# A change to a kernel

A Trainium2 kernel in Tile. Each change is traced through the code before it is run; then its result is given, and at the end why.

## The inputs

From the reference program:

~~~python
kernel_name = 'mk_adj_preln_d4_adj_256_4c0c42'
~~~

The reference program's inputs, by name, type and shape:

~~~text
x: float32 [32, 512, 256]
adj: int32 [512, 512]
L0_gnn_W: float32 [256, 256]
L0_gnn_a: float32 [512, 1]
L1_gnn_W: float32 [256, 256]
L1_gnn_a: float32 [512, 1]
L2_gnn_W: float32 [256, 256]
L2_gnn_a: float32 [4, 128]
L3_gnn_mlp1_w: float32 [256, 512]
L3_gnn_mlp1_b: float32 [512]
L3_gnn_mlp2_w: float32 [512, 256]
L3_gnn_mlp2_b: float32 [256]
L3_gnn_W_fc: float32 [512, 512]
L3_gnn_a_fc: float32 [1024, 1]
L3_gnn_W_hand: float32 [256, 256]
L3_gnn_a_hand: float32 [512, 1]
~~~

## The kernel

This version passes the check below.

~~~python
from contextlib import ExitStack
import concourse.bass as bass
import concourse.tile as tile
from concourse import mybir
from concourse.masks import make_identity
from concourse._compat import with_exitstack
FP = mybir.dt.float32
BF = mybir.dt.bfloat16
I32 = mybir.dt.int32
AF = mybir.ActivationFunctionType
OP = mybir.AluOpType
AX = mybir.AxisListType
EPS = 1.0e-5
P = 128
LIMIT = 2.0e17
NEG = -(2.0 ** 100)
@with_exitstack
def fast(ctx, tc, flag, x, adj, w0, a0, w1, a1, w2, a2, mlp1_w, mlp1_b, mlp2_w, mlp2_b,
         w_fc, a_fc, w_hand, a_hand, out):
    nc = tc.nc
    B, N, F = x.shape
    NT = N // P
    KF = F // P
    H = mlp1_w.shape[1]
    KH = H // P
    NH = a2.shape[0]
    D = F // NH
    NS = 4
    LEAD = 20
    const = ctx.enter_context(tc.tile_pool(name="const", bufs=1))
    work = ctx.enter_context(tc.tile_pool(name="work", bufs=2))
    psum = ctx.enter_context(tc.tile_pool(name="psum", bufs=1, space=bass.MemoryType.PSUM))
    def bank():
        return psum.tile([P, N], FP, tag="b", name="b", bufs=8)
    ident = const.tile([P, P], FP, name="ident")
    make_identity(nc, ident)
    neg_half = const.tile([P, NT], FP, name="neg_half")
    nc.vector.memset(neg_half, -0.5)
    minus1 = const.tile([P, 1], FP, name="minus1")
    nc.vector.memset(minus1, -1.0)
    seen = const.tile([P, 5 * B], FP, name="seen")
    def load_x(b):
        t = work.tile([P, NT, F], FP, tag="x", name="x", bufs=NS + 1)
        nc.sync.dma_start(t, x[b].rearrange("(t p) f -> p t f", p=P))
        return t
    xts = {b: load_x(b) for b in range(NS)}
    def load_a(a, alpha, name):
        ft = a.shape[0] // (2 * P)
        t = const.tile([P, ft, 3], FP, name=name)
        for s, c in ((0, 2), (1, 0)):
            nc.sync.dma_start(
                t[:, :, c:c + 1],
                a[s * ft * P:(s + 1) * ft * P, :].rearrange("(t p) o -> p t o", p=P),
            )
        nc.vector.tensor_scalar_mul(t[:, :, 1:2], t[:, :, 0:1], alpha - 1.0)
        nc.vector.tensor_scalar_mul(t[:, :, 2:3], t[:, :, 2:3], 1.0 - alpha)
        return t
    def project(dst, block, kt, a_cols):
        ft, n = a_cols.shape[1], a_cols.shape[2]
        for k in range(kt):
            p = bank()
            for f in range(ft):
                nc.tensor.transpose(p[:, f * P:(f + 1) * P], block(k, f), ident)
            wT = work.tile([P, N], FP, tag="y", name="wT", bufs=8)
            nc.scalar.copy(wT[:, :ft * P], p[:, :ft * P])
            q = bank()
            for f in range(ft):
                nc.tensor.matmul(
                    q[:, :n], wT[:, f * P:(f + 1) * P], a_cols[:, f, :], start=(f == 0), stop=(f == ft - 1)
                )
            d = dst(k)
            nc.vector.tensor_copy(d, q[:, :n] if len(d.shape) == 2 else q[:, :n].rearrange("p (h c) -> p h c", c=3))
    def load_w(w, a, alpha, name):
        kt, cols = w.shape[0] // P, w.shape[1]
        t = const.tile([P, kt, cols + 3], FP, name=name)
        wr = w.rearrange("(k p) f -> p k f", p=P)
        for c in range(0, cols, F):
            nc.sync.dma_start(t[:, :, c + (3 if c else 0):c + (3 if c else 0) + F], wr[:, :, c:c + F])
        a_cols = load_a(a, alpha, name + "a")
        def block(k, f):
            c = f * P + (3 if f * P >= F else 0)
            return t[:, k, c:c + P]
        project(lambda k: t[:, k, F:F + 3], block, kt, a_cols)
        return t
    W0 = load_w(w0, a0, 0.2, "W0")
    adj_sb = work.tile([P, NT, N], I32, tag="w", name="adj", bufs=5)
    nc.sync.dma_start(adj_sb, adj.rearrange("(t p) j -> p t j", p=P))
    pos = work.tile([P, NT, N], FP, tag="w", name="pos", bufs=5)
    nc.vector.tensor_scalar(pos, adj_sb, 0.0, None, op0=OP.is_gt)
    own = work.tile([P, NT, N], FP, tag="w", name="own", bufs=5)
    nc.gpsimd.affine_select(
        out=own, in_=pos, pattern=[[P, NT], [-1, N]], base=0, channel_multiplier=1,
        compare_op=OP.not_equal, fill=1.0,
    )
    maskT = const.tile([P, NT, N], BF, name="maskT")
    for j in range(NT):
        p = bank()
        for t in range(NT):
            nc.tensor.transpose(p[:, t * P:(t + 1) * P], own[:, t, j * P:(j + 1) * P], ident)
        nc.scalar.copy(maskT[:, j, :], p)
    differ = const.tile([P, 2], FP, name="differ")
    nc.vector.tensor_tensor(own, own, pos, op=OP.subtract)
    nc.vector.tensor_reduce(differ[:, 0:1], own, AX.XY, OP.max)
    nc.vector.tensor_scalar(own, adj_sb, 0.0, None, op0=OP.not_equal)
    nc.vector.tensor_tensor(own, own, pos, op=OP.subtract)
    nc.vector.tensor_reduce(differ[:, 1:2], own, AX.XY, OP.max)
    W1 = load_w(w1, a1, 0.01, "W1")
    CH = D + 3
    W2 = const.tile([P, KF, NH, CH], FP, name="W2")
    raw2 = work.tile([P, KF, F], FP, tag="y2", name="raw2", bufs=4)
    nc.sync.dma_start(raw2, w2.rearrange("(k p) f -> p k f", p=P))
    nc.vector.tensor_copy(W2[:, :, :, :D], raw2.rearrange("p k (h d) -> p k h d", d=D))
    A2 = const.tile([P, KF, NH * 3], FP, name="A2")
    nc.vector.memset(A2, 0.0)
    for h in range(NH):
        t, r = divmod(h * D, P)
        for s, c in ((0, 2), (1, 0)):
            nc.sync.dma_start(
                A2[r:r + D, t, h * 3 + c:h * 3 + c + 1],
                a2[h:h + 1, s * D:(s + 1) * D].rearrange("o d -> d o"),
            )
    A2v = A2.rearrange("p k (h c) -> p (k h) c", c=3)
    nc.vector.tensor_scalar_mul(A2v[:, :, 1:2], A2v[:, :, 0:1], -0.8)
    nc.vector.tensor_scalar_mul(A2v[:, :, 2:3], A2v[:, :, 2:3], 0.8)
    project(lambda k: W2[:, k, :, D:], lambda k, f: raw2[:, k, f * P:(f + 1) * P], KF, A2)
    WM1 = const.tile([P, KF, H], FP, name="WM1")
    nc.sync.dma_start(WM1, mlp1_w.rearrange("(k p) f -> p k f", p=P))
    WFC = load_w(w_fc, a_fc, 0.2, "WFC")
    WM2 = const.tile([P, KH, F], FP, name="WM2")
    nc.sync.dma_start(WM2, mlp2_w.rearrange("(k p) f -> p k f", p=P))
    WHA = load_w(w_hand, a_hand, 0.2, "WHA")
    b1 = const.tile([P, KH], FP, name="bias1")
    b2 = const.tile([P, KF], FP, name="bias2")
    with nc.allow_non_contiguous_dma(reason="bias vectors onto partitions"):
        nc.sync.dma_start(b1, mlp1_b.rearrange("(t p) -> p t", p=P))
        nc.sync.dma_start(b2, mlp2_b.rearrange("(t p) -> p t", p=P))
    def small(shape, name):
        return work.tile([P] + shape, FP, tag=name, name=name, bufs=2 * NS)
    def norm_t(xt):
        st = small([NT, 6], "st")
        mv = small([NT, 2], "mv")
        for t in range(NT):
            nc.vector.bn_stats(st[:, t, :], xt[:, t, :])
            nc.vector.bn_aggr(mv[:, t, :], st[:, t, :])
        rs = small([NT], "rs")
        nc.gpsimd.tensor_scalar_add(rs, mv[:, :, 1], EPS)
        nc.gpsimd.tensor_tensor(rs, rs, neg_half, OP.pow)
        yield
        xn = work.tile([P, NT, F], FP, tag="xn", name="xn", bufs=3)
        for t in range(NT):
            nc.vector.tensor_scalar(
                xn[:, t, :], xt[:, t, :], mv[:, t, 0:1], rs[:, t:t + 1], op0=OP.subtract, op1=OP.mult
            )
        yield
        hT = work.tile([P, KF, N], FP, tag="hT", name="hT", bufs=3)
        for k in range(KF):
            p = bank()
            for t in range(NT):
                nc.tensor.transpose(p[:, t * P:(t + 1) * P], xn[:, t, k * P:(k + 1) * P], ident)
            nc.scalar.activation(hT[:, k, :], p, AF.Relu)
        yield
        return hT
    noted = iter(range(5 * B))
    def note(e):
        c = next(noted)
        nc.vector.tensor_reduce(seen[:, c:c + 1], e, AX.XY, OP.max)
    def values(hT, w):
        v = work.tile([P, NT, F + 3], FP, tag="v", name="v", bufs=3)
        for t in range(NT):
            ps = bank()
            for k in range(KF):
                nc.tensor.matmul(
                    ps[:, :F + 3], hT[:, k, t * P:(t + 1) * P], w[:, k, :], start=(k == 0), stop=(k == KF - 1)
                )
            nc.scalar.activation(v[:, t, F:], ps[:, F:F + 3], AF.Exp)
            pj = v[:, t, F:F + 1]
            nc.scalar.activation(v[:, t, :F], ps[:, :F], AF.Copy, scale=pj)
            if t % 2:
                yield
        note(v[:, :, F:])
        return v
    def linear_t(inT, w, bias, name):
        kt, ft = inT.shape[1], w.shape[2] // P
        o = work.tile([P, ft, N], FP, tag=name, name=name, bufs=2)
        for f in range(ft):
            p = bank()
            for k in range(kt):
                nc.tensor.matmul(p, w[:, k, f * P:(f + 1) * P], inT[:, k, :], start=(k == 0), stop=(k == kt - 1))
            nc.scalar.activation(o[:, f, :], p, AF.Relu, bias=bias[:, f:f + 1])
            yield
        return o
    def weights(r_col, t_col, masked=True):
        r = bank()
        for t in range(NT):
            nc.tensor.transpose(r[:, t * P:(t + 1) * P], r_col(t).to_broadcast([P, P]), ident)
        wt = work.tile([P, NT, N], FP, tag="w", name="w", bufs=5)
        for j in range(NT):
            if masked:
                nc.vector.scalar_tensor_tensor(
                    wt[:, j, :], r, t_col(j), maskT[:, j, :], op0=OP.max, op1=OP.mult
                )
            else:
                nc.vector.tensor_scalar(wt[:, j, :], r, t_col(j), None, op0=OP.max)
        return wt
    def pair():
        return work.tile([P, 2, F], FP, tag="y", name="y", bufs=8)
    def aggregate(p, wt, t, rhs):
        for j in range(NT):
            nc.tensor.matmul(p, wt[:, j, t * P:(t + 1) * P], rhs(j), start=(j == 0), stop=(j == NT - 1))
    def reciprocal(den):
        r = small([1], "rden") if len(den.shape) == 2 else small([NH, 1], "rden4")
        nc.vector.reciprocal(r, den)
        return r
    def plain(hT, w):
        v = yield from values(hT, w)
        wt = weights(lambda t: v[:, t, F + 2:F + 3], lambda j: v[:, j, F + 1:F + 2])
        yield
        return v, wt
    def averages(v, wt, t):
        p = bank()
        aggregate(p[:, :F + 1], wt, t, lambda j: v[:, j, :F + 1])
        return p[:, :F], reciprocal(p[:, F:F + 1])
    def add_elu(xr, r, q):
        nc.vector.scalar_tensor_tensor(r, q, 1.0, r, op0=OP.min, op1=OP.add)
        nc.vector.scalar_tensor_tensor(xr, r, -1.0, xr, op0=OP.add, op1=OP.add)
    def elu2_plus1(r, q):
        nc.vector.tensor_scalar_min(q, q, 1.0)
        nc.scalar.activation(q, q, AF.Exp, bias=minus1)
        nc.gpsimd.tensor_tensor(r, r, q, op=OP.add)
    def layer0(xt):
        v, wt = yield from plain((yield from norm_t(xt)), W0)
        for t0 in range(0, NT, 2):
            r, q = pair(), pair()
            for i in range(2):
                p, rd = averages(v, wt, t0 + i)
                nc.scalar.activation(q[:, i, :], p, AF.Exp, scale=rd)
                nc.scalar.activation(r[:, i, :], p, AF.Relu, scale=rd)
            add_elu(xt[:, t0:t0 + 2, :], r, q)
            yield
    def layer1(xt):
        v, wt = yield from plain((yield from norm_t(xt)), W1)
        for t0 in range(0, NT, 2):
            r = pair()
            for i in range(2):
                p, rd = averages(v, wt, t0 + i)
                nc.scalar.activation(r[:, i, :], p, AF.Relu, scale=rd)
            xr = xt[:, t0:t0 + 2, :]
            nc.gpsimd.tensor_tensor(xr, xr, r, op=OP.add)
            yield
    def layer2(xt):
        hT = yield from norm_t(xt)
        v = work.tile([P, NT, NH, CH], FP, tag="v2", name="v2", bufs=2)
        for t in range(NT):
            ps = bank()
            for k in range(KF):
                nc.tensor.matmul(
                    ps[:, :NH * CH], hT[:, k, t * P:(t + 1) * P], W2[:, k, :, :], start=(k == 0), stop=(k == KF - 1)
                )
            pv = ps[:, :NH * CH].rearrange("p (h c) -> p h c", c=CH)
            nc.scalar.activation(v[:, t, :, D:], pv[:, :, D:], AF.Exp)
            nc.vector.tensor_tensor(
                v[:, t, :, :D], pv[:, :, :D], v[:, t, :, D:D + 1].to_broadcast([P, NH, D]), op=OP.mult
            )
            if t % 2:
                yield
        note(v.rearrange("p t h c -> p (t h) c")[:, :, D:])
        ys = [pair(), pair()]
        for h in range(NH):
            wt = weights(lambda t: v[:, t, h, D + 2:D + 3], lambda j: v[:, j, h, D + 1:D + 2])
            yield
            p = bank()
            for t in range(NT):
                aggregate(p[:, t * (D + 1):(t + 1) * (D + 1)], wt, t, lambda j: v[:, j, h, :D + 1])
            pv = p[:, :NT * (D + 1)].rearrange("p (t c) -> p t c", c=D + 1)
            r = reciprocal(pv[:, :, D:])
            for i in range(2):
                nc.vector.tensor_tensor(
                    ys[i][:, :, h * D:(h + 1) * D], pv[:, 2 * i:2 * i + 2, :D],
                    r[:, 2 * i:2 * i + 2, :].to_broadcast([P, 2, D]), op=OP.mult
                )
            yield
        for i in range(2):
            y, q = ys[i], pair()
            nc.scalar.activation(q, y, AF.Exp)
            nc.scalar.activation(y, y, AF.Relu)
            add_elu(xt[:, 2 * i:2 * i + 2, :], y, q)
        yield
    def layer3(xt):
        oT = yield from linear_t((yield from norm_t(xt)), WM1, b1, "oT")
        v = work.tile([P, NT, H + 3], FP, tag="v3", name="v3", bufs=2)
        for t in range(NT):
            ps = [bank(), bank()]
            for c, n in ((0, F + 3), (1, F)):
                for k in range(KH):
                    nc.tensor.matmul(
                        ps[c][:, :n], oT[:, k, t * P:(t + 1) * P], WFC[:, k, c * (F + 3):c * (F + 3) + n],
                        start=(k == 0), stop=(k == KH - 1),
                    )
            nc.scalar.activation(v[:, t, F:F + 3], ps[0][:, F:F + 3], AF.Exp)
            pj = v[:, t, F:F + 1]
            for c in range(2):
                nc.scalar.activation(
                    v[:, t, c * (F + 3):c * (F + 3) + F], ps[c][:, :F], AF.Copy, scale=pj
                )
            yield
        note(v[:, :, F:F + 3])
        wt = weights(lambda t: v[:, t, F + 2:F + 3], lambda j: v[:, j, F + 1:F + 2], masked=False)
        yield
        ys = []
        for t in range(NT):
            y, q = pair(), pair()
            for c, n in ((0, F + 1), (1, F)):
                ps = bank()
                aggregate(ps[:, :n], wt, t, lambda j: v[:, j, c * (F + 3):c * (F + 3) + n])
                if c == 0:
                    rd = reciprocal(ps[:, F:F + 1])
                nc.scalar.activation(q[:, c, :], ps[:, :F], AF.Exp, scale=rd)
                nc.scalar.activation(y[:, c, :], ps[:, :F], AF.Relu, scale=rd)
            elu2_plus1(y, q)
            ys.append(y)
            yield
        for f in range(KH):
            p = bank()
            for t in range(NT):
                nc.tensor.transpose(
                    p[:, t * P:(t + 1) * P], ys[t].rearrange("p a f -> p (a f)")[:, f * P:(f + 1) * P], ident
                )
            nc.vector.scalar_tensor_tensor(oT[:, f, :], p, -1.0, oT[:, f, :], op0=OP.add, op1=OP.add)
            if f % 2:
                yield
        rT = yield from linear_t(oT, WM2, b2, "rT")
        v, wt = yield from plain(rT, WHA)
        for t0 in range(0, NT, 2):
            y, q = pair(), pair()
            for i in range(2):
                p, rd = averages(v, wt, t0 + i)
                nc.scalar.activation(q[:, i, :], p, AF.Exp, scale=rd)
                nc.scalar.activation(y[:, i, :], p, AF.Relu, scale=rd)
            elu2_plus1(y, q)
            p = bank()
            for i in range(2):
                for k in range(KF):
                    nc.tensor.transpose(
                        p[:, (i * KF + k) * P:(i * KF + k + 1) * P], rT[:, k, (t0 + i) * P:(t0 + i + 1) * P], ident
                    )
            yf = y.rearrange("p a f -> p (a f)")
            nc.vector.scalar_tensor_tensor(yf, p, -1.0, yf, op0=OP.add, op1=OP.add)
            nc.scalar.activation(y, y, AF.Relu)
            xr = xt[:, t0:t0 + 2, :]
            nc.gpsimd.tensor_tensor(xr, xr, y, op=OP.add)
            yield
    def batch(b):
        xt = xts.pop(b)
        for layer in (layer0, layer1, layer2, layer3):
            if layer is layer3 and b + NS < B:
                xts[b + NS] = load_x(b + NS)
            yield from layer(xt)
        nc.sync.dma_start(out[b].rearrange("(t p) f -> p t f", p=P), xt)
    def stream(first):
        for b in range(first, B, NS):
            yield from batch(b)
    live = []
    for i in range(NS):
        live.append(stream(i))
        if i + 1 < NS:
            for _ in range(LEAD):
                for g in live:
                    next(g)
    while live:
        for g in list(live):
            if next(g, live) is live:
                live.remove(g)
    worst = const.tile([P, 3], FP, name="worst")
    nc.vector.tensor_reduce(worst[:, 0:1], seen, AX.X, OP.max)
    nc.vector.tensor_scalar(worst[:, 0:1], worst[:, 0:1], LIMIT, None, op0=OP.is_gt)
    nc.vector.tensor_copy(worst[:, 1:3], differ)
    bad = const.tile([P, 1], FP, name="bad")
    nc.vector.tensor_reduce(bad, worst, AX.X, OP.max)
    p = bank()
    nc.tensor.transpose(p[:1, :P], bad, ident)
    one = const.tile([1, 1], FP, name="one")
    nc.vector.tensor_reduce(one, p[:1, :P], AX.X, OP.max)
    nc.vector.tensor_scalar(flag, one, 0.5, None, op0=OP.is_gt)
@with_exitstack
def general(
    ctx: ExitStack,
    tc: tile.TileContext,
    x: bass.AP,
    adj: bass.AP,
    w0: bass.AP,
    a0: bass.AP,
    w1: bass.AP,
    a1: bass.AP,
    w2: bass.AP,
    a2: bass.AP,
    mlp1_w: bass.AP,
    mlp1_b: bass.AP,
    mlp2_w: bass.AP,
    mlp2_b: bass.AP,
    w_fc: bass.AP,
    a_fc: bass.AP,
    w_hand: bass.AP,
    a_hand: bass.AP,
    out: bass.AP,
):
    nc = tc.nc
    B, N, F = x.shape
    P = 128
    NT = N // P
    KF = F // P
    H = mlp1_w.shape[1]
    KH = H // P
    NH = a2.shape[0]
    D = F // NH
    NS = 1
    const = ctx.enter_context(tc.tile_pool(name="const", bufs=1))
    work = ctx.enter_context(tc.tile_pool(name="work", bufs=2))
    psum = ctx.enter_context(tc.tile_pool(name="psum", bufs=1, space=bass.MemoryType.PSUM))
    def bank_tr():
        return psum.tile([P, NT, P], FP, tag="tr", name="tr", bufs=4)
    def bank_mm():
        return psum.tile([P, N], FP, tag="mm", name="mm", bufs=2)
    def bank_av():
        return psum.tile([P, N], FP, tag="av", name="av", bufs=2)
    ident = const.tile([P, P], FP, name="ident")
    make_identity(nc, ident)
    neg_half = const.tile([P, NT], FP, name="neg_half")
    nc.vector.memset(neg_half, -0.5)
    minus1 = const.tile([P, 1], FP, name="minus1")
    nc.vector.memset(minus1, -1.0)
    adj_sb = work.tile([P, NT, N], I32, tag="u", name="adj", bufs=4)
    nc.sync.dma_start(adj_sb, adj.rearrange("(t p) j -> p t j", p=P))
    m_pos = const.tile([P, NT, N], BF, name="m_pos")
    nc.vector.tensor_scalar(m_pos, adj_sb, 0.0, NEG, op0=OP.is_le, op1=OP.mult)
    m_nz = const.tile([P, NT, N], BF, name="m_nz")
    nc.vector.tensor_scalar(m_nz, adj_sb, 0.0, NEG, op0=OP.is_equal, op1=OP.mult)
    m_self = const.tile([P, NT, N], BF, name="m_self")
    nc.gpsimd.affine_select(
        out=m_self, in_=m_pos, pattern=[[P, NT], [-1, N]], base=0, channel_multiplier=1,
        compare_op=OP.not_equal, fill=0.0,
    )
    row_nz = const.tile([P, NT], FP, name="row_nz")
    nc.vector.tensor_reduce(row_nz, m_nz, AX.X, OP.max)
    nc.vector.tensor_scalar(row_nz, row_nz, -0.5, None, op0=OP.is_gt)
    def load_w(w, name, extra):
        kt, cols = w.shape[0] // P, w.shape[1]
        t = const.tile([P, kt, cols + extra], FP, name=name)
        nc.sync.dma_start(t[:, :, :cols], w.rearrange("(k p) f -> p k f", p=P))
        return t
    def project(dst, wt, a_cols, cols):
        kt, ft, n = wt.shape[1], cols // P, dst.shape[2]
        for k in range(kt):
            p = bank_tr()
            for f in range(ft):
                nc.tensor.transpose(p[:, f, :], wt[:, k, f * P:(f + 1) * P], ident)
            wT = work.tile([P, NT, P], FP, tag="e", name="wT", bufs=4)
            nc.scalar.copy(wT[:, :ft, :], p[:, :ft, :])
            q = bank_mm()
            for f in range(ft):
                nc.tensor.matmul(q[:, :n], wT[:, f, :], a_cols[:, f, :], start=(f == 0), stop=(f == ft - 1))
            nc.vector.tensor_copy(dst[:, k, :], q[:, :n])
    def load_a(a, name):
        ft = a.shape[0] // (2 * P)
        t = const.tile([P, ft, 2], FP, name=name)
        for s in range(2):
            nc.sync.dma_start(
                t[:, :, s:s + 1],
                a[s * ft * P:(s + 1) * ft * P, :].rearrange("(t p) o -> p t o", p=P),
            )
        return t
    W0 = load_w(w0, "W0", 2)
    project(W0[:, :, F:], W0, load_a(a0, "A0"), F)
    W1 = load_w(w1, "W1", 2)
    project(W1[:, :, F:], W1, load_a(a1, "A1"), F)
    W2 = load_w(w2, "W2", 2 * NH)
    A2 = const.tile([P, KF, 2 * NH], FP, name="A2")
    nc.vector.memset(A2, 0.0)
    for h in range(NH):
        t, r = divmod(h * D, P)
        for s in range(2):
            nc.sync.dma_start(
                A2[r:r + D, t, s * NH + h:s * NH + h + 1],
                a2[h:h + 1, s * D:(s + 1) * D].rearrange("o d -> d o"),
            )
    project(W2[:, :, F:], W2, A2, F)
    WM1 = load_w(mlp1_w, "WM1", 0)
    WFC = load_w(w_fc, "WFC", 2)
    project(WFC[:, :, H:], WFC, load_a(a_fc, "AFC"), H)
    WM2 = load_w(mlp2_w, "WM2", 0)
    WHA = load_w(w_hand, "WHA", 2)
    project(WHA[:, :, F:], WHA, load_a(a_hand, "AHA"), F)
    b1 = const.tile([P, KH], FP, name="b1")
    b2 = const.tile([P, KF], FP, name="b2")
    with nc.allow_non_contiguous_dma(reason="bias vectors onto partitions"):
        nc.sync.dma_start(b1, mlp1_b.rearrange("(t p) -> p t", p=P))
        nc.sync.dma_start(b2, mlp2_b.rearrange("(t p) -> p t", p=P))
    def small(shape, name):
        return work.tile([P] + shape, FP, tag=name, name=name, bufs=4)
    def norm_t(xt):
        st = small([NT, 6], "st")
        mv = small([NT, 2], "mv")
        for t in range(NT):
            nc.vector.bn_stats(st[:, t, :], xt[:, t, :])
            nc.vector.bn_aggr(mv[:, t, :], st[:, t, :])
        ve = small([NT], "ve")
        nc.gpsimd.tensor_scalar_add(ve, mv[:, :, 1], EPS)
        rs = small([NT], "rs")
        nc.gpsimd.tensor_tensor(rs, ve, neg_half, OP.pow)
        yield
        xn = work.tile([P, NT, F], FP, tag="xn", name="xn")
        for t in range(NT):
            nc.vector.tensor_scalar(
                xn[:, t, :], xt[:, t, :], mv[:, t, 0:1], rs[:, t:t + 1], op0=OP.subtract, op1=OP.mult
            )
        hT = work.tile([P, KF, N], FP, tag="hT", name="hT")
        for k in range(KF):
            p = bank_tr()
            for t in range(NT):
                nc.tensor.transpose(p[:, t, :], xn[:, t, k * P:(k + 1) * P], ident)
            nc.scalar.activation(hT[:, k, :], p.rearrange("p t i -> p (t i)"), AF.Relu)
        yield
        return hT
    def linear(inT, w, cols):
        kt = inT.shape[1]
        hs = work.tile([P, NT, cols], FP, tag="hs", name="hs", bufs=NS)
        for t in range(NT):
            n = min(cols, N)
            p = bank_mm()
            for k in range(kt):
                nc.tensor.matmul(
                    p[:, :n], inT[:, k, t * P:(t + 1) * P], w[:, k, :n], start=(k == 0), stop=(k == kt - 1)
                )
            if t % 2 == 0:
                nc.scalar.copy(hs[:, t, :n], p[:, :n])
            else:
                nc.vector.tensor_copy(hs[:, t, :n], p[:, :n])
            yield
        if cols > N:
            r = cols - N
            p = bank_mm()
            for t in range(NT):
                for k in range(kt):
                    nc.tensor.matmul(
                        p[:, t * r:(t + 1) * r], inT[:, k, t * P:(t + 1) * P], w[:, k, N:],
                        start=(k == 0), stop=(k == kt - 1),
                    )
            nc.vector.tensor_copy(hs[:, :, N:], p[:, :NT * r].rearrange("p (t r) -> p t r", r=r))
        return hs
    def linear_t(inT, w, bias, name):
        kt, ft = inT.shape[1], w.shape[2] // P
        o = work.tile([P, ft, N], FP, tag=name, name=name, bufs=2)
        for f in range(ft):
            p = bank_mm()
            for k in range(kt):
                nc.tensor.matmul(p, w[:, k, f * P:(f + 1) * P], inT[:, k, :], start=(k == 0), stop=(k == kt - 1))
            nc.scalar.activation(o[:, f, :], p, AF.Relu, bias=bias[:, f:f + 1])
            yield
        return o
    def logits(hs, i_col, j_col, alpha, mask):
        s_i = hs[:, :, i_col]
        p = bank_tr()
        for t in range(NT):
            nc.tensor.transpose(p[:, t, :], hs[:, t, j_col:j_col + 1].to_broadcast([P, P]), ident)
        sj = work.tile([P, N], FP, tag="sj", name="sj", bufs=3)
        nc.scalar.copy(sj, p.rearrange("p t i -> p (t i)"))
        yield
        asi = small([NT], "asi")
        nc.vector.tensor_scalar_mul(asi, s_i, alpha)
        nz = small([NT], "nz")
        nm = small([NT], "nm")
        if mask is None:
            mx = small([1], "mx1")
            nc.vector.tensor_reduce(mx, sj, AX.X, OP.max)
            nc.vector.tensor_scalar(nz, s_i, mx, -1.0, op0=OP.add, op1=OP.mult)
            rows = [sj] * NT
            u = work.tile([P, NT, N], FP, tag="u", name="w", bufs=4)
        else:
            u = work.tile([P, NT, N], FP, tag="u", name="u", bufs=4)
            for t in range(NT):
                nc.gpsimd.tensor_add(u[:, t, :], sj, mask[:, t, :])
            mx = small([NT], "mx")
            nc.vector.tensor_reduce(mx, u, AX.X, OP.max)
            nc.vector.scalar_tensor_tensor(nz, mx, -1.0, s_i, op0=OP.mult, op1=OP.subtract)
            rows = [u[:, t, :] for t in range(NT)]
        nc.vector.scalar_tensor_tensor(nm, nz, alpha, nz, op0=OP.mult, op1=OP.min)
        yield
        return rows, u, asi, nm
    def weights(hs, i_col, alpha, rows, w, asi, nm):
        den = small([NT], "den")
        for t in range(NT):
            e = work.tile([P, N], FP, tag="e", name="e", bufs=4)
            nc.scalar.activation(e, rows[t], AF.Identity, bias=asi[:, t:t + 1], scale=alpha)
            nc.vector.scalar_tensor_tensor(e, rows[t], hs[:, t, i_col:i_col + 1], e, op0=OP.add, op1=OP.max)
            nc.scalar.activation(w[:, t, :], e, AF.Exp, bias=nm[:, t:t + 1], accum_out=den[:, t:t + 1])
            if t % 2:
                yield
        rden = small([NT], "rden")
        nc.vector.reciprocal(rden, den)
        wT = work.tile([P, NT, N], FP, tag="wT", name="wT")
        for j in range(NT):
            p = bank_tr()
            for t in range(NT):
                nc.tensor.transpose(p[:, t, :], w[:, t, j * P:(j + 1) * P], ident)
            src = p.rearrange("p t i -> p (t i)")
            if j % 2 == 0:
                nc.vector.tensor_copy(wT[:, j, :], src)
            else:
                nc.scalar.copy(wT[:, j, :], src)
            if j % 2:
                yield
        return wT, rden
    def attention(hs, i_col, j_col, alpha, mask):
        lg = yield from logits(hs, i_col, j_col, alpha, mask)
        return (yield from weights(hs, i_col, alpha, *lg))
    def aggregate(p, wT, hs, t, c0, c1):
        for j in range(NT):
            nc.tensor.matmul(
                p, wT[:, j, t * P:(t + 1) * P], hs[:, j, c0:c1], start=(j == 0), stop=(j == NT - 1)
            )
    def ytile():
        return work.tile([P, N], FP, tag="y", name="y", bufs=8)
    def etile():
        return work.tile([P, N], FP, tag="el", name="el", bufs=3)
    def elu_plus1(y, twice):
        q = etile()
        nc.vector.tensor_scalar_min(q, y, 0.0)
        nc.scalar.activation(q, q, AF.Exp)
        if twice:
            nc.scalar.activation(q, q, AF.Exp, bias=minus1)
        nc.vector.scalar_tensor_tensor(y, y, 0.0, q, op0=OP.max, op1=OP.add)
    TP = N // F
    def averages(wT, rden, hs, t0):
        p = bank_av()
        for i in range(TP):
            aggregate(p[:, i * F:(i + 1) * F], wT, hs, t0 + i, 0, F)
        y = ytile()
        for i in range(TP):
            s = rden[:, t0 + i:t0 + i + 1]
            nc.vector.tensor_scalar_mul(y[:, i * F:(i + 1) * F], p[:, i * F:(i + 1) * F], s)
        return y
    def rows_of(xt, t0):
        return xt[:, t0:t0 + TP, :].rearrange("p t f -> p (t f)")
    def layer0(xt):
        hs = yield from linear((yield from norm_t(xt)), W0, F + 2)
        wT, rden = yield from attention(hs, F, F + 1, 0.2, m_self)
        for t0 in range(0, NT, TP):
            y = averages(wT, rden, hs, t0)
            elu_plus1(y, False)
            xr = rows_of(xt, t0)
            nc.vector.scalar_tensor_tensor(xr, y, -1.0, xr, op0=OP.add, op1=OP.add)
            yield
    def layer1(xt):
        hs = yield from linear((yield from norm_t(xt)), W1, F + 2)
        wT, rden = yield from attention(hs, F, F + 1, 0.01, m_nz)
        for t0 in range(0, NT, TP):
            y = averages(wT, rden, hs, t0)
            xr = rows_of(xt, t0)
            nc.vector.scalar_tensor_tensor(xr, y, 0.0, xr, op0=OP.max, op1=OP.add)
            yield
    def layer2(xt):
        hs = yield from linear((yield from norm_t(xt)), W2, F + 2 * NH)
        ys = [ytile() for _ in range(0, NT, TP)]
        ahead = yield from logits(hs, F, F + NH, 0.2, m_nz)
        for h in range(NH):
            lg = ahead
            if h + 1 < NH:
                ahead = yield from logits(hs, F + h + 1, F + NH + h + 1, 0.2, m_nz)
            wT, rden = yield from weights(hs, F + h, 0.2, *lg)
            rz = small([NT], "rz")
            nc.vector.tensor_mul(rz, rden, row_nz)
            p = bank_av()
            for t in range(NT):
                aggregate(p[:, t * D:(t + 1) * D], wT, hs, t, h * D, (h + 1) * D)
            for i, y in enumerate(ys):
                t0 = i * TP
                nc.vector.tensor_mul(
                    y.rearrange("p (t f) -> p t f", f=F)[:, :, h * D:(h + 1) * D],
                    p[:, t0 * D:(t0 + TP) * D].rearrange("p (t d) -> p t d", d=D),
                    rz[:, t0:t0 + TP].unsqueeze(2).to_broadcast([P, TP, D]),
                )
            yield
        for i, y in enumerate(ys):
            elu_plus1(y, False)
            xr = rows_of(xt, i * TP)
            nc.vector.scalar_tensor_tensor(xr, y, -1.0, xr, op0=OP.add, op1=OP.add)
            yield
    def layer3(xt):
        oT = yield from linear_t((yield from norm_t(xt)), WM1, b1, "oT")
        hs = yield from linear(oT, WFC, H + 2)
        wT, rden = yield from attention(hs, H, H + 1, 0.2, None)
        ys = []
        for t in range(NT):
            p = bank_av()
            aggregate(p, wT, hs, t, 0, H)
            y = ytile()
            nc.vector.tensor_scalar_mul(y, p, rden[:, t:t + 1])
            elu_plus1(y, True)
            ys.append(y)
            yield
        for f in range(KH):
            p = bank_tr()
            for t in range(NT):
                nc.tensor.transpose(p[:, t, :], ys[t][:, f * P:(f + 1) * P], ident)
            nc.vector.scalar_tensor_tensor(
                oT[:, f, :], p.rearrange("p t i -> p (t i)"), -1.0, oT[:, f, :], op0=OP.add, op1=OP.add
            )
        yield
        rT = yield from linear_t(oT, WM2, b2, "rT")
        hs = yield from linear(rT, WHA, F + 2)
        wT, rden = yield from attention(hs, F, F + 1, 0.2, m_pos)
        for t0 in range(0, NT, TP):
            y = averages(wT, rden, hs, t0)
            elu_plus1(y, True)
            p = bank_tr()
            pf = p.rearrange("p t i -> p (t i)")
            for i in range(TP):
                for k in range(KF):
                    nc.tensor.transpose(
                        p[:, i * KF + k, :], rT[:, k, (t0 + i) * P:(t0 + i + 1) * P], ident
                    )
            nc.vector.scalar_tensor_tensor(y, pf, -1.0, y, op0=OP.add, op1=OP.add)
            xr = rows_of(xt, t0)
            nc.vector.scalar_tensor_tensor(xr, y, 0.0, xr, op0=OP.max, op1=OP.add)
            yield
    with tc.For_i(0, B, 1) as b:
        xt = work.tile([P, NT, F], FP, tag="x", name="x", bufs=1)
        nc.sync.dma_start(xt, x[bass.ds(b, 1)].rearrange("b (t p) f -> p (b t) f", p=P))
        for layer in (layer0, layer1, layer2, layer3):
            for _ in layer(xt):
                pass
        nc.sync.dma_start(out[bass.ds(b, 1)].rearrange("b (t p) f -> p (b t) f", p=P), xt)
@with_exitstack
def kernel_body(ctx: ExitStack, tc: tile.TileContext, *args):
    nc = tc.nc
    keep = ctx.enter_context(tc.tile_pool(name="keep", bufs=1))
    flag = keep.tile([1, 1], I32, name="flag")
    fast(tc, flag, *args)
    bad = nc.values_load(flag[0:1, 0:1], min_val=0, max_val=1)
    with tc.If(bad > 0):
        general(tc, *args)
_INS = [
    "x", "adj", "L0_gnn_W", "L0_gnn_a", "L1_gnn_W", "L1_gnn_a", "L2_gnn_W", "L2_gnn_a",
    "L3_gnn_mlp1_w", "L3_gnn_mlp1_b", "L3_gnn_mlp2_w", "L3_gnn_mlp2_b",
    "L3_gnn_W_fc", "L3_gnn_a_fc", "L3_gnn_W_hand", "L3_gnn_a_hand",
]
def kernel(**inputs):
    import numpy as _np
    import concourse.bacc as _bacc
    from concourse.bass_utils import run_bass_kernel_spmd as _run
    nc = _bacc.Bacc("TRN2", target_bir_lowering=False, num_devices=1)
    arrays, args = {}, []
    for name in _INS:
        a = _np.ascontiguousarray(inputs[name])
        arrays[f"in_{name}_dram"] = a
        args.append(
            nc.dram_tensor(f"in_{name}_dram", a.shape, mybir.dt.from_np(a.dtype), kind="ExternalInput").ap()
        )
    args.append(nc.dram_tensor("out_0_dram", arrays["in_x_dram"].shape, FP, kind="ExternalOutput").ap())
    with tile.TileContext(nc) as tc:
        kernel_body(tc, *args)
    r = _run(nc, [arrays], core_ids=[0])
    return r.results[0]["out_0_dram"]
~~~

## The check

Each version is built for the chip and then run in the instruction-level simulator with its race detector on. The run must end, and the outputs must be finite and agree with the reference within bounds. A version can fail by a data race, a semaphore race, a deadlock, NaN or inf, wrong values, a read of memory that it has not written, or a refusal by the build. The simulator fills memory that was never written with NaN and refuses most reads of bytes that still belong to an earlier tile. Tile gives a tile its slot at its first write; tiles of one tag take their slots in the order in which the code first writes them, while other ready work may be reordered; a deadlock over slots is found when the kernel is built.

## Change 1, to the kernel above

~~~diff
--- before.py
+++ after.py
@@ -30,6 +30,7 @@
     const = ctx.enter_context(tc.tile_pool(name="const", bufs=1))
     work = ctx.enter_context(tc.tile_pool(name="work", bufs=2))
     psum = ctx.enter_context(tc.tile_pool(name="psum", bufs=1, space=bass.MemoryType.PSUM))
+    dram = ctx.enter_context(tc.tile_pool(name="dram", bufs=1, space=bass.MemoryType.DRAM))
     def bank():
         return psum.tile([P, N], FP, tag="b", name="b", bufs=8)
     ident = const.tile([P, P], FP, name="ident")
@@ -83,11 +84,11 @@
         project(lambda k: t[:, k, F:F + 3], block, kt, a_cols)
         return t
     W0 = load_w(w0, a0, 0.2, "W0")
-    adj_sb = work.tile([P, NT, N], I32, tag="w", name="adj", bufs=5)
+    adj_sb = work.tile([P, NT, N], I32, tag="w", name="adj", bufs=4)
     nc.sync.dma_start(adj_sb, adj.rearrange("(t p) j -> p t j", p=P))
-    pos = work.tile([P, NT, N], FP, tag="w", name="pos", bufs=5)
+    pos = work.tile([P, NT, N], FP, tag="w", name="pos", bufs=4)
     nc.vector.tensor_scalar(pos, adj_sb, 0.0, None, op0=OP.is_gt)
-    own = work.tile([P, NT, N], FP, tag="w", name="own", bufs=5)
+    own = work.tile([P, NT, N], FP, tag="w", name="own", bufs=4)
     nc.gpsimd.affine_select(
         out=own, in_=pos, pattern=[[P, NT], [-1, N]], base=0, channel_multiplier=1,
         compare_op=OP.not_equal, fill=1.0,
@@ -107,7 +108,7 @@
     W1 = load_w(w1, a1, 0.01, "W1")
     CH = D + 3
     W2 = const.tile([P, KF, NH, CH], FP, name="W2")
-    raw2 = work.tile([P, KF, F], FP, tag="y2", name="raw2", bufs=4)
+    raw2 = work.tile([P, KF, F], FP, tag="hT", name="raw2", bufs=3)
     nc.sync.dma_start(raw2, w2.rearrange("(k p) f -> p k f", p=P))
     nc.vector.tensor_copy(W2[:, :, :, :D], raw2.rearrange("p k (h d) -> p k h d", d=D))
     A2 = const.tile([P, KF, NH * 3], FP, name="A2")
@@ -189,11 +190,17 @@
             nc.scalar.activation(o[:, f, :], p, AF.Relu, bias=bias[:, f:f + 1])
             yield
         return o
-    def weights(r_col, t_col, masked=True):
-        r = bank()
-        for t in range(NT):
-            nc.tensor.transpose(r[:, t * P:(t + 1) * P], r_col(t).to_broadcast([P, P]), ident)
-        wt = work.tile([P, NT, N], FP, tag="w", name="w", bufs=5)
+    def spread(cols):
+        n = cols.shape[1]
+        row = dram.tile([n, NT, P], FP, tag=f"row{n}", name=f"row{n}", bufs=NS)
+        with nc.allow_non_contiguous_dma(reason="a column into a row"):
+            for h in range(n):
+                nc.sync.dma_start(row[h].rearrange("t p -> p t"), cols[:, h, :])
+        return row
+    def weights(row, t_col, masked=True):
+        r = work.tile([P, N], FP, tag="r", name="r", bufs=6)
+        nc.sync.dma_start(r, row.rearrange("t p -> (t p)").partition_broadcast(P))
+        wt = work.tile([P, NT, N], FP, tag="w", name="w", bufs=4)
         for j in range(NT):
             if masked:
                 nc.vector.scalar_tensor_tensor(
@@ -202,8 +209,8 @@
             else:
                 nc.vector.tensor_scalar(wt[:, j, :], r, t_col(j), None, op0=OP.max)
         return wt
-    def pair():
-        return work.tile([P, 2, F], FP, tag="y", name="y", bufs=8)
+    def pair(tag="y"):
+        return work.tile([P, 2, F], FP, tag=tag, name=tag, bufs=8 if tag == "y" else 3)
     def aggregate(p, wt, t, rhs):
         for j in range(NT):
             nc.tensor.matmul(p, wt[:, j, t * P:(t + 1) * P], rhs(j), start=(j == 0), stop=(j == NT - 1))
@@ -213,7 +220,9 @@
         return r
     def plain(hT, w):
         v = yield from values(hT, w)
-        wt = weights(lambda t: v[:, t, F + 2:F + 3], lambda j: v[:, j, F + 1:F + 2])
+        r = spread(v[:, :, F + 2:F + 3].rearrange("p t o -> p o t"))
+        yield
+        wt = weights(r[0], lambda j: v[:, j, F + 1:F + 2])
         yield
         return v, wt
     def averages(v, wt, t):
@@ -230,7 +239,7 @@
     def layer0(xt):
         v, wt = yield from plain((yield from norm_t(xt)), W0)
         for t0 in range(0, NT, 2):
-            r, q = pair(), pair()
+            r, q = pair(), pair("q")
             for i in range(2):
                 p, rd = averages(v, wt, t0 + i)
                 nc.scalar.activation(q[:, i, :], p, AF.Exp, scale=rd)
@@ -264,9 +273,11 @@
             if t % 2:
                 yield
         note(v.rearrange("p t h c -> p (t h) c")[:, :, D:])
+        rows = spread(v[:, :, :, D + 2].rearrange("p t h -> p h t"))
+        yield
         ys = [pair(), pair()]
         for h in range(NH):
-            wt = weights(lambda t: v[:, t, h, D + 2:D + 3], lambda j: v[:, j, h, D + 1:D + 2])
+            wt = weights(rows[h], lambda j: v[:, j, h, D + 1:D + 2])
             yield
             p = bank()
             for t in range(NT):
@@ -280,7 +291,7 @@
                 )
             yield
         for i in range(2):
-            y, q = ys[i], pair()
+            y, q = ys[i], pair("q")
             nc.scalar.activation(q, y, AF.Exp)
             nc.scalar.activation(y, y, AF.Relu)
             add_elu(xt[:, 2 * i:2 * i + 2, :], y, q)
@@ -304,11 +315,13 @@
                 )
             yield
         note(v[:, :, F:F + 3])
-        wt = weights(lambda t: v[:, t, F + 2:F + 3], lambda j: v[:, j, F + 1:F + 2], masked=False)
+        r = spread(v[:, :, F + 2:F + 3].rearrange("p t o -> p o t"))
+        yield
+        wt = weights(r[0], lambda j: v[:, j, F + 1:F + 2], masked=False)
         yield
         ys = []
         for t in range(NT):
-            y, q = pair(), pair()
+            y, q = pair(), pair("q")
             for c, n in ((0, F + 1), (1, F)):
                 ps = bank()
                 aggregate(ps[:, :n], wt, t, lambda j: v[:, j, c * (F + 3):c * (F + 3) + n])
@@ -331,7 +344,7 @@
         rT = yield from linear_t(oT, WM2, b2, "rT")
         v, wt = yield from plain(rT, WHA)
         for t0 in range(0, NT, 2):
-            y, q = pair(), pair()
+            y, q = pair(), pair("q")
             for i in range(2):
                 p, rd = averages(v, wt, t0 + i)
                 nc.scalar.activation(q[:, i, :], p, AF.Exp, scale=rd)
~~~

### Trace

1. Hunks in order.
 - A DRAM pool `dram` is added, bufs=1.
 - `adj`, `pos` and `own` (tag "w") go from bufs 5 to 4.
 - `raw2` moves from tag "y2" (4) to tag "hT" (3).
 - `spread` is new: DRAM tiles `row1`/`row4`, bufs=NS=4, written by sync DMAs. `weights` loads tile `r` (SBUF tag "r", 6 slots) by broadcast DMA instead of transposing into a PSUM bank. "w" has 4 slots.
 - `pair(tag)`: "y" keeps 8, "q" has 3.
 - `plain`, `layer2` and `layer3` call `spread` and gain a `yield` each.
 - `q` in layers 0, 2, 3 and the hand part comes from tag "q".

2. Shapes. A bank `[P, N]` FP is 2 KiB, so N=512, NT=4. `TP = N // F` and the layer3 pair views give F=256, KF=2, H=512, KH=4. `small([NH, 1], "rden4")` receives a `[P, NT, 1]` reciprocal, so NH=4, D=64, CH=67.

3. Is there space? Before, in bytes per partition: x 20480, y 16384, w 40960, y2 8192, xn 12288, hT 12288, v 12480, v2 8576, oT 16384, rT 8192, v3 16512, smalls 1792, sum 174528. Constants come to about 30592 with B=32, so about 205120 in all. Change: -8192 (w), -8192 (y2), +12288 (r), +6144 (q) = +2048, about 207168. The Trainium skill puts usable SBUF near 208 KiB = 212992. About 6 KiB remains; it fits.

4. Are the new operands legal and written? `spread` writes `row[h]` viewed (t p) as "p t" from `cols[:, h, :]`, `[128, 4]`; for `plain`, `cols` is `v[:, :, F+2:F+3]` as p o t, n=1. The Exp in `values` wrote column F+2 for all four t. The load reads `row` as (t p), 512 floats, broadcast to 128 partitions: value i sits at column i, as the removed transposes gave. A source may repeat in a DMA. The column write and row read go through one DRAM tile, whose dependency Tile tracks. In layer2 `v[:, :, :, D + 2]` gives p h t, n=4, and `rows[h]` picks the head. Values and order close.

5. `raw2` in tag "hT": 2048 bytes in a 4096-byte slot, last read in `project` before any `hT` is written. Closed.

6. Do the added yields move the streams? Yields per layer after the change: `norm_t` 3, `values` 2, spread 1, weights 1, averages 2: layer0 = layer1 = 9. Layer2: 3+2+1+8+1 = 15. Layer3: 3+4+4+1+1+4+2+2+(2+1+1)+2 = 27. Batch total 60 (before: 8+8+14+25 = 55). `LEAD` remains 20, so stream 3 starts 60 steps behind stream 0. Before, that put it 5 steps behind stream 0's phase; now stream 3's batch 3 and stream 0's batch 4 run in the same phase. The old warmup took 60 `next(g)` on a 55-yield batch without a default, so stream 0 had a batch 4: B>4.

7. Live tiles per tag, phases p, p-20, p-40, p. "hT" is live in segments 3-5, 12-14, 21-23, 36-40: at most 3 of 3. "v" in 4-9, 13-18, 55-60: at most 3 of 3. "v2" 22-32: 2 of 2. "oT" 37-54: 2 of 2. "v3" 41-50: 2 of 2. "rT" 53-60: 2 of 2. "w": one per stream, 4 of 4. "r" is used up within a segment. These close.

8. Tag "x", 5 slots: with streams 0 and 3 both loading at segment 34, more than five tiles are requested. Loads are in order of use (b6, b8, b7, b9), each is needed only after a previous batch's out DMA, and nothing else waits on them before that. Closed.

9. Tag "y", 8 slots. Layer3 starts at segment 34, so `ys` tiles are first written in segments 47, 48, 49, 50 and all are read through 52, since each `f` transposes `ys[t]` for every t. Layer2's two `ys` are first written in segment 26 and last read in 33. Take stream 0 in batch 4 at segment 50: stream 1 is at 30, stream 2 at 10, stream 3 at 50.
 - After round 49: stream 0 holds 3, stream 1 holds 2, stream 3 holds 3, total 8. Stream 2's segment 9 tile has been consumed.
 - Round 50: stream 0's fourth `y` needs a ninth slot, stream 3's a tenth.
 The old offsets peak at 8: at old segment 47 stream 0 has 4, stream 1 has 2, and stream 2 has `r` and `q`. The count model agrees with the passing code.

10. Can reordering free a slot? Stream 0's three tiles are read by the transposes of every `f`, and each `f`'s bank stays held until its fourth is transposed too. Stream 3's three likewise. Only stream 1's two remain, released in segment 33 after aggregating head 3 in segment 32, which needs a PSUM bank. Tag "b" has 8 slots, taken in code order:
 - round 50: stream 0 `ps` for c=0 and c=1; the Relu into `y` is blocked, so 2 banks stay. Stream 1 takes one and frees it. Stream 3: 2 more stay.
 - round 51: stream 0's transposes for f=0,1 start with `ys[0]` but need `ys[3]`: 2 stay. Stream 1 (segment 31) uses no bank. Stream 3: 2 stay. Total 8.
 - round 52: stream 0's f=2 needs a ninth bank, and stream 1's head-3 bank comes after it in the order.
 Stream 1's bank waits for stream 0's, stream 0's banks wait for a "y" slot, and that slot waits for stream 1's head 3. The cycle is closed.

11. Does the case exist? It needs stream 1 in batch 5, so B of 6 or more. The printed inputs give B=32. B=5 would leave 4+4=8 `y` tiles, which fits; B=32 meets the cycle.

12. Tag "q", 3 slots: in round 50 streams 0 and 3 hold one each, with a third free. It adds no earlier block.

13. Weighing: data paths and space close. The fault found is the tag "y" and "b" cycle, caused by a 60-step batch against `LEAD = 20`. It follows from slot order and not from timing, so the forecast is a deadlock found when the kernel is built.

Verdict before the run: it deadlocks (chance of passing: 10 in 100).

### Result

The version deadlocked.

~~~text
DeadlockException: Deadlock detected!
Tile x_3297 (needed by I-3298, InstDMACopy from kernel.py::45) is waiting for a slot of tag 'x' (without tag= or offset=, a tile's tag is its name) of pool 'work' (bufs=5); all of that tag's slots are held by x_1458, x_2330, x_3266, x_838, x_86.
Tile y_4003 (needed by I-4013, InstActivation from kernel.py::331) is waiting for a slot of tag 'y' (without tag= or offset=, a tile's tag is its name) of pool 'work' (bufs=8); all of that tag's slots are held by y_3731, y_3732, y_3791, y_3826, y_3847, y_3911, y_3932, y_3982.
Tile b_4115 (needed by I-4116, InstMatmult from kernel.py::338) is waiting for a slot of tag 'b' (without tag= or offset=, a tile's tag is its name) of pool 'psum' (bufs=8); all of that tag's slots are held by b_4005, b_4014, b_4060, b_4069, b_4079, b_4085, b_4103, b_4109.
If the tiles on a line above must be live at the same time, raise bufs= for their tag or give some of them another tag.
  line 772, in kernel: with tile.TileContext(nc) as tc:
~~~

## Trying a fix

Step 9 of the trace already found this fault. `y_4003` waits while all 8 "y" slots are held, and `b_4115` waits on 8 held banks. `x_3297` waits beside them. `LEAD = 20` against a 60-step batch aligns streams 0 and 3, so the repair must separate their phases.

~~~diff
--- before.py
+++ after.py
@@ -27,5 +27,5 @@
     D = F // NH
     NS = 4
-    LEAD = 20
+    LEAD = 22
     const = ctx.enter_context(tc.tile_pool(name="const", bufs=1))
     work = ctx.enter_context(tc.tile_pool(name="work", bufs=2))
~~~

Stream 3 now runs 66 steps behind stream 0, six phases after batch 4. When one stream holds four layer3 `ys`, the others hold at most three: 7 of 8 "y" slots. Counted in code order, "v2", "v3", "oT" and "rT" peak at 2 of 2, "v" and "hT" stay within 3, and "w" at 4. SBUF size is unchanged. The risks left are the out-of-order "x" prefetch and a data fault in the DRAM rows that the deadlock hid. Chance of passing: 85 in 100.

The patched version passed the check.

The run confirms that a stagger of 22 removes the deadlock with all eight "y" slots and the added yields kept; the patched version was not run on a chip. The patch cures the fault. It gives up only the old stagger and adds no dependency. The 7 of 8 count and the other peaks come from the code; the pass agrees with them but prints none. `LEAD = 22` stays tied to the 60-step batch. The word "must" before the patch is too strong: the message also offers more slots, and by the trace's count ten "y" slots would hold 4+2+4 tiles for 4096 bytes more of the 6 KiB left. That repair was not run.

## Why change 1 failed

The rule, stated under "The check", is that tiles of one tag are first written in the order in which the code writes them. A tile held across yields keeps its slot while the other streams take theirs, so a tile that does not fit beside what the streams hold has to wait. The wait is harmless if some holder can give up its slot without the waiting tile and without anything that waits behind it, as for the "x" loads of step 8. Here no holder of a "y" slot could.

Before the change, a batch of 55 steps against a lag of 60 left stream 3 five phases behind stream 0's next batch. That offset kept the "y" peak at 8.

On a chip. The build stops while the instructions are being ordered, so no program exists and nothing reaches a chip.

The trace in hindsight. The trace's forecast was right. Steps 9 and 10 decided it and hold: 3+2+3 "y" tiles, then 2+2+2+2 banks, with the ninth bank at `f=2`.

Recounted: segments of 9, 9, 15 and 27 give 60; the old 8, 8, 14 and 25 give 55; the tag bytes sum to 174528, plus 2048 of growth.

Step 11 rested on B, which the printed inputs give as 32. The deadlock agrees with a B that is large enough. F, NH and the total for the constants in step 3 were inferred. Space with eight "y" slots is settled by the pass, since the patched version changes no tile.

To carry over. When a change adds yields to interleaved generators, recount the yields per batch against the fixed lead. Then sum, round by round, the slots of each shared tag held across yields, and follow the blocked tiles into the PSUM tag.
